# A change to a kernel

A Trainium2 kernel in raw Bass. Each change is traced through the code before it is run; then its result is given, and at the end why.

## The inputs

From the reference program:

~~~python
kernel_name = 'mk_cond_resid_d2_seqx_r2_36115d'
_drawn_inputs = setup_inputs
def setup_inputs(seed: int=0):
    np.random.seed(seed)
    _w = jnp.asarray
    def _rec_inputs():
        import jax
        import jax.numpy as jnp
        _rk = jax.random.key(seed)
        x = -7.109e-05 + 0.9999 * jax.random.normal(jax.random.fold_in(_rk, 1), (32, 128, 1024), jnp.float32)
        _lenS = 128 - jax.random.randint(jax.random.fold_in(_rk, 7), (32,), 0, max(1, 128 // 4) + 1, jnp.int32)
        _lenS2 = 128 - jax.random.randint(jax.random.fold_in(_rk, 8), (32,), 0, max(1, 128 // 4) + 1, jnp.int32)
        itok_B_1_198 = jax.random.randint(jax.random.fold_in(_rk, 11), (32,), 1, 199, jnp.int32)
        cond_1 = jax.random.uniform(jax.random.fold_in(_rk, 12), (32, 1), jnp.float32, 0.0, 1.37214)
        return (x, itok_B_1_198, cond_1)
    x, itok_B_1_198, cond_1 = _rec_inputs()
    def _L0_cond_setup():
        import jax, jax.numpy as jnp
        import numpy as np
        B, C, T = (128, 128, 1024)
        S, D = (200, 128)
        key = jax.random.key(seed)
        k1, k2, k3 = jax.random.split(key, 3)
        x = jax.random.normal(k1, (B, C, T), dtype=jnp.float32)
        conditions = jax.random.randint(k2, (B,), 0, S, dtype=jnp.int64)
        weights = jax.random.normal(k3, (S, C, D), dtype=jnp.float32) / jnp.sqrt(jnp.float32(C))
        return {'x': x, 'conditions': conditions, 'weights': weights}
    _L0_cond_all = _L0_cond_setup()
    _L0_cond_in = {k: v for k, v in _L0_cond_all.items() if k in ('weights',)}
    del _L0_cond_all
    def _L1_cond_setup():
        import jax, jax.numpy as jnp
        import numpy as np
        B, S, D_MODEL, NHEAD = (4, 1024, 1024, 16)
        HEAD_DIM = D_MODEL // NHEAD
        key = jax.random.key(seed)
        ks = jax.random.split(key, 6)
        scale = 1.0 / np.sqrt(D_MODEL)
        return {'hidden_states': jax.random.normal(ks[0], (B, S, D_MODEL), dtype=jnp.float32), 'attention_precision': jax.random.uniform(ks[1], (B, 1, 1), dtype=jnp.float32, minval=0.5, maxval=2.0), 'Wq': jax.random.normal(ks[2], (D_MODEL, D_MODEL), dtype=jnp.float32) * scale, 'Wk': jax.random.normal(ks[3], (D_MODEL, D_MODEL), dtype=jnp.float32) * scale, 'Wv': jax.random.normal(ks[4], (D_MODEL, D_MODEL), dtype=jnp.float32) * scale, 'Wo': jax.random.normal(ks[5], (D_MODEL, D_MODEL), dtype=jnp.float32) * scale}
    _L1_cond_all = _L1_cond_setup()
    _L1_cond_in = {k: v for k, v in _L1_cond_all.items() if k in ('Wq', 'Wk', 'Wv', 'Wo')}
    del _L1_cond_all
    return {'x': x, 'itok_B_1_198': itok_B_1_198, 'cond_1': cond_1, 'L0_cond_weights': _L0_cond_in['weights'], 'L1_cond_Wq': _L1_cond_in['Wq'], 'L1_cond_Wk': _L1_cond_in['Wk'], 'L1_cond_Wv': _L1_cond_in['Wv'], 'L1_cond_Wo': _L1_cond_in['Wo']}
def setup_inputs(seed=0):
    import zlib
    import numpy as np
    out = dict(_drawn_inputs(seed))
    spreads = {}
    factors = {}
    for name, (base, spread) in spreads.items():
        noise = np.random.default_rng([zlib.crc32(name.encode()), seed]).standard_normal(out[name].shape)
        drawn = base * np.exp(spread * noise) if base else spread * noise
        out[name] = jnp.asarray(drawn.astype(out[name].dtype))
    for name, factor in factors.items():
        out[name] = (out[name] * factor).astype(out[name].dtype)
    return out
~~~

## The kernel

This version passes the check below.

~~~python
from contextlib import ExitStack
import numpy as np
import concourse.bass as bass
from concourse import mybir
B, S, D, H, HD = 32, 128, 1024, 16, 64
GB = 4
NG = B // GB
T = GB * S
DC = D // 128
NC = 4
NW = 200
NEG = -3.0e38
def cond_attention(nc, x, idx, cond, w0, wq, wk, wv, wo, mask_d, ident_d, out):
    f32, f32r, i32 = mybir.dt.float32, mybir.dt.float32r, mybir.dt.int32
    ACT, ALU, AX = mybir.ActivationFunctionType, mybir.AluOpType, mybir.AxisListType.X
    pe, act, dve, pool, sp = nc.tensor, nc.scalar, nc.vector, nc.gpsimd, nc.sync
    x1_d = nc.dram_tensor("x1_scratch", [B, 128, D], f32).ap()
    xt_d = nc.dram_tensor("xt_scratch", [NG, 128, DC * T], f32).ap()
    at_d = nc.dram_tensor("at_scratch", [NG, 128, DC * T], f32).ap()
    ctx = ExitStack()
    with ctx:
        def sb(name, shape, dt=f32):
            return ctx.enter_context(nc.sbuf_tensor("t_" + name, shape, dt))
        def pb(name):
            return ctx.enter_context(nc.psum_tensor("p_" + name, [128, 512], f32))
        def sem(name):
            return ctx.enter_context(nc.semaphore(name))
        WH = [sb(f"WH{n}", [128, DC, 512], f32r) for n in range(3)]
        WL = [sb(f"WL{n}", [128, DC, 512], f32r) for n in range(3)]
        XH = sb("XH", [128, DC, T], f32r)
        XL = sb("XL", [128, DC, T], f32r)
        XS = sb("XS", [128, DC, T])
        VH = sb("VH", [128, GB, 512], f32r)
        VL = sb("VL", [128, GB, 512], f32r)
        QH = sb("QH", [128, T], f32r)
        QL = sb("QL", [128, T], f32r)
        KH = sb("KH", [128, GB, 256], f32r)
        KL = sb("KL", [128, GB, 256], f32r)
        xr = sb("xr", [128, D])
        xh = sb("xh", [128, 512], f32r)
        xl = sb("xl", [128, 512], f32r)
        wr = sb("wr", [128, 128])
        wh = sb("wh", [128, 128], f32r)
        wl = sb("wl", [128, 128], f32r)
        WR = [sb(f"WR{n}", [128, 512]) for n in range(2)]
        SS = [sb(f"SS{n}", [128, 2, 128]) for n in range(2)]
        PP = [sb(f"PP{n}", [128, 2, 128]) for n in range(2)]
        PTH = [sb(f"PTH{n}", [128, 2, 128], f32r) for n in range(2)]
        PTL = [sb(f"PTL{n}", [128, 2, 128], f32r) for n in range(2)]
        AT = [sb(f"AT{n}", [128, T]) for n in range(2)]
        mask = sb("mask", [128, 128])
        ident = sb("ident", [128, 128])
        beta = sb("beta", [128, B])
        ix = sb("ix", [1, B], i32)
        ix2 = sb("ix2", [1, B], i32)
        st = sb("st", [128, 2, 8])
        PJ = [pb("PJ0"), pb("PJ1")]
        SC = [pb("SC0"), pb("SC1")]
        PT = [pb("PT0"), pb("PT1")]
        PV = pb("PV")
        LP = pb("LP")
        class Count:
            def __init__(self, name):
                self.sem, self.n = sem(name), 0
            def done(self, ins, by=1):
                ins.then_inc(self.sem, by)
                self.n += by
                return (self.sem, self.n)
        c_pe, c_act, c_dve = Count("pe_done"), Count("act_done"), Count("dve_done")
        waited = {}
        def wait(eng, *marks):
            for m in marks:
                if m is None:
                    continue
                key = (id(eng), id(m[0]))
                if waited.get(key, 0) < m[1]:
                    waited[key] = m[1]
                    eng.wait_ge(m[0], m[1])
        def PE(ins):
            return c_pe.done(ins)
        def A(ins):
            return c_act.done(ins)
        def V(ins):
            return c_dve.done(ins)
        l_x, l_w, l_xs = Count("load_x"), Count("load_w0"), Count("load_xs")
        l_xsb = [Count(f"load_xs_b{b}") for b in range(GB)]
        l_wr = [Count(f"load_wr{n}") for n in range(2)]
        l_c = [Count(f"load_c{n}") for n in range(4)]
        l_x1 = [Count(f"load_x1_{n}") for n in range(2)]
        s_x1, s_xt = Count("store_x1"), Count("store_xt")
        s_at = [Count(f"store_at{n}") for n in range(2)]
        s_out = [Count(f"store_out{n}") for n in range(2)]
        def split(dst_h, dst_l, src, src_ready, dst_free, before=None):
            wait(act, *src_ready, *dst_free)
            mh = A(act.activation(dst_h, src, ACT.Copy))
            wait(dve, *src_ready, *dst_free, mh)
            ml = V(dve.tensor_tensor(dst_l, src, dst_h.bitcast(f32), ALU.subtract))
            return mh, ml
        m_mask = l_c[0].done(sp.dma_start(mask[:], mask_d), 16)
        m_ident = l_c[1].done(sp.dma_start(ident[:], ident_d), 16)
        m_ix = l_c[2].done(sp.dma_start(ix[:], idx), 16)
        m_b = l_c[3].done(sp.dma_start(beta[:], cond.to_broadcast([128, B])), 16)
        wait(dve, m_ix)
        m = V(dve.tensor_scalar(ix2[:], ix[:], 0, NW, ALU.is_lt, ALU.mult))
        wait(dve, m)
        m = V(dve.tensor_tensor(ix[:], ix[:], ix2[:], ALU.add))
        wait(dve, m)
        m_ix = V(dve.tensor_scalar(ix2[:], ix[:], 0, NW - 1, ALU.max, ALU.min))
        wait(dve, m_b)
        m_beta = V(dve.tensor_scalar(beta[:], beta[:], 4.0, None, ALU.min))
        m_kz = V(dve.memset(KH[:].bitcast(f32), 0.0))
        m_kz = V(dve.memset(KL[:].bitcast(f32), 0.0))
        free_wr = [[], []]
        w_ready = [[None] * DC for _ in range(3)]
        w_free = [[] for _ in range(3)]
        n_wr = [0]
        def load_weight(slot, src, half, d):
            n = n_wr[0] % 2
            n_wr[0] += 1
            wait(sp, *free_wr[n])
            loaded = l_wr[n].done(sp.dma_start(WR[n][:], src[d * 128:(d + 1) * 128, half * 512:(half + 1) * 512]), 16)
            def finish():
                ms = split(WH[slot][:, d, :], WL[slot][:, d, :], WR[n][:], [loaded], w_free[slot])
                free_wr[n] = list(ms)
                w_ready[slot][d] = ms
            return finish
        todo = []
        place = [0]
        order = [0]
        def at(p, stage):
            order[0] += 1
            todo.append((max(p, place[0]), order[0], stage))
        def hook():
            place[0] += 1
            while True:
                ready = [t for t in todo if t[0] <= place[0]]
                if not ready:
                    return
                t = min(ready)
                todo.remove(t)
                t[2]()
        def weights_at(p, slot, src, half, every=2, lag=3):
            for d in range(DC):
                def start(d=d, p=p):
                    fin = load_weight(slot, src, half, d)
                    at(p + every * d + lag, fin)
                at(p + every * d, start)
        L = dict(x_free=[], w_free=[], h_free=[], lp_free=[])
        xs_free = []
        xs_ready = [[] for _ in range(GB)]
        def layer0(g, b, p, step=3):
            bb = g * GB + b
            box = {}
            def load():
                wait(sp, *L["x_free"])
                box["x"] = l_x.done(sp.dma_start(xr[:], x[bb]), 16)
                wait(sp, m_ix, *L["w_free"])
                r = sp.value_load(ix2[0:1, bb:bb + 1], min_val=0, max_val=NW - 1)
                box["w"] = l_w.done(sp.dma_start(wr[:], w0[bass.ds(r, 1), :, :].rearrange("o c d -> (o c) d")), 16)
            def split_w():
                box["ws"] = split(wh[:], wl[:], wr[:], [box["w"]], L["w_free"])
                box["x1"], box["st"], box["tp"] = [None, None], [None, None], [None, None]
            def half_a(h):
                c = slice(h * 512, (h + 1) * 512)
                box["xs"] = split(xh[:], xl[:], xr[:, c], [box["x"]], L["h_free"])
                wait(pe, *box["ws"], *box["xs"], *L["lp_free"])
                pe.matmul(LP[:], wh[:], xh[:], start=True, stop=False)
                pe.matmul(LP[:], wh[:], xl[:], start=False, stop=False)
                mm = PE(pe.matmul(LP[:], wl[:], xh[:], start=False, stop=True))
                L["h_free"] = [mm]
                wait(dve, mm)
                box["x1"][h] = V(dve.tensor_tensor(xr[:, c], LP[:], xr[:, c], ALU.add))
                L["lp_free"] = [box["x1"][h]]
                if h == 1:
                    L["w_free"] = [mm]
                    wait(sp, *box["x1"])
                    box["st"] = s_x1.done(sp.dma_start(x1_d[bb], xr[:]), 16)
            def half_b(h):
                wait(pe, box["x1"][h], m_ident)
                for k in range(4):
                    t = h * 4 + k
                    mm = pe.transpose(LP[:, k * 128:(k + 1) * 128], xr[:, t * 128:(t + 1) * 128], ident[:])
                mm = PE(mm)
                wait(act, mm, *xs_free)
                ev = A(act.activation(XS[:, h * 4:h * 4 + 4, b * 128:(b + 1) * 128],
                                      LP[:].rearrange("p (k s) -> p k s", k=4), ACT.Copy))
                L["lp_free"] = [ev]
                xs_ready[b].append(ev)
                if h == 1:
                    L["x_free"] = [mm, box["st"]]
                    if b == GB - 1:
                        wait(sp, *[m for r in xs_ready for m in r])
                        box["xt"] = s_xt.done(sp.dma_start(xt_d[g], XS[:].rearrange("p d t -> p (d t)")), 16)
                        st_xt.append(box["xt"])
            at(p, load)
            at(p + 2 * step, split_w)
            at(p + 2 * step, lambda: half_a(0))
            at(p + 3 * step, lambda: half_b(0))
            at(p + 4 * step, lambda: half_a(1))
            at(p + 5 * step, lambda: half_b(1))
        st_xt = []
        x_ready = [[None] * GB for _ in range(DC)]
        def split_xt(d, free):
            ready = [m for r in xs_ready for m in r]
            ms = split(XH[:, d, :], XL[:, d, :], XS[:, d, :], ready, free)
            for b in range(GB):
                x_ready[d][b] = ms
            return ms
        def reload_xs(src, g, marks, extra=()):
            wait(sp, *marks, *extra)
            m = l_xs.done(sp.dma_start(XS[:].rearrange("p d t -> p (d t)"), src[g]), 16)
            for b in range(GB):
                xs_ready[b][:] = [m]
        nblk = [0]
        pj_free = [[], []]
        def block(lhs, rhs, ready, per_chunk=None):
            n = nblk[0] % 2
            nblk[0] += 1
            wait(pe, *pj_free[n])
            for d in range(DC):
                wait(pe, *ready(d))
                (lh, ll), (rh, rl) = lhs(d), rhs(d)
                pe.matmul(PJ[n][:], lh, rh, start=(d == 0), stop=False)
                pe.matmul(PJ[n][:], lh, rl, start=False, stop=False)
                mm = pe.matmul(PJ[n][:], ll, rh, start=False, stop=(d == DC - 1))
                mark = None
                if per_chunk or d == DC - 1:
                    mark = PE(mm)
                if per_chunk:
                    per_chunk(d, mark)
                hook()
            return n, mark
        v_ready, v_free = [None] * GB, [[] for _ in range(GB)]
        q_ready, k_ready = [None], [None]
        q_free, k_free = [[]], [[]]
        def row_block(slot, b):
            cols = slice(b * 128, (b + 1) * 128)
            return block(lambda d: (XH[:, d, cols], XL[:, d, cols]),
                         lambda d: (WH[slot][:, d, :], WL[slot][:, d, :]),
                         lambda d: [*w_ready[slot][d], *x_ready[d][b]])
        def col_block(slot, c, per_chunk=None):
            cols = slice(c * 128, (c + 1) * 128)
            return block(lambda d: (WH[slot][:, d, cols], WL[slot][:, d, cols]),
                         lambda d: (XH[:, d, :], XL[:, d, :]),
                         lambda d: [*w_ready[slot][d], *[m for b in range(GB) for m in x_ready[d][b]]],
                         per_chunk)
        def v_block(b):
            n, mm = row_block(2, b)
            v_ready[b] = split(VH[:, b, :], VL[:, b, :], PJ[n][:], [mm], v_free[b])
            pj_free[n] = list(v_ready[b])
            w_free[2] = [mm]
        def q_block(g, c):
            n, mm = col_block(0, c)
            w_free[0] = [mm]
            wait(dve, mm, m_beta)
            pj = PJ[n][:].rearrange("p (b s) -> p b s", b=GB)
            sc = V(dve.tensor_tensor(pj, pj, beta[:, g * GB:(g + 1) * GB].unsqueeze(2).to_broadcast([128, GB, 128]), ALU.mult))
            q_ready[0] = split(QH[:], QL[:], PJ[n][:], [sc], q_free[0])
            pj_free[n] = list(q_ready[0])
        def k_block(c, per_chunk=None):
            n, mm = col_block(1, c, per_chunk)
            w_free[1] = [mm]
            pj = PJ[n][:].rearrange("p (b s) -> p b s", b=GB)
            ms = []
            for h in range(2):
                r, k = slice(64 * h, 64 * h + 64), slice(128 * h, 128 * h + 128)
                wait(act, mm, m_kz, *k_free[0])
                mh = A(act.activation(KH[r, :, k], pj[r], ACT.Copy))
                wait(dve, mh, mm, *k_free[0])
                ml = V(dve.tensor_tensor(KL[r, :, k], pj[r], KH[r, :, k].bitcast(f32), ALU.subtract))
                ms += [mh, ml]
            k_ready[0] = ms
            pj_free[n] = list(ms)
        sc_free, pt_free = [[], []], [[], []]
        pv_free = [[]]
        ss_free, pp_free, pth_free = [[], []], [[], []], [[], []]
        at_free = [[], []]
        n_at = [0]
        at_done = [[] for _ in range(NG)]
        def attention(g, ph, c, p0, places=(0, 2, 4, 6), lags=(3, 4, 6)):
            an = n_at[0] % 2
            n_at[0] += 1
            ev = []
            def unit(u):
                z, o = u % 2, (u % 2) * 256
                box = {}
                bank = SC[z]
                def scores():
                    cols = slice(u * 128, (u + 1) * 128)
                    wait(pe, *q_ready[0], *k_ready[0], *sc_free[z])
                    pe.matmul(bank[:, 0:256], QH[:, cols], KH[:, u, :], start=True, stop=False)
                    pe.matmul(bank[:, 0:256], QH[:, cols], KL[:, u, :], start=False, stop=False)
                    mm = PE(pe.matmul(bank[:, 0:256], QL[:, cols], KH[:, u, :], start=False, stop=True))
                    if u == GB - 1:
                        q_free[0], k_free[0] = [mm], [mm]
                    wait(dve, mm, m_mask, *ss_free[z])
                    ms = V(dve.scalar_tensor_tensor(
                        out=SS[z][:], in0=bank[:, 0:256].rearrange("p (h k) -> p h k", h=2), scalar=HD ** -0.5,
                        in1=mask[:].unsqueeze(1).to_broadcast([128, 2, 128]), op0=ALU.mult, op1=ALU.add))
                    sc_free[z] = [ms]
                    wait(dve, ms)
                    mx = V(dve.tensor_reduce(st[:, z, 0:2], SS[z][:], AX, ALU.max, negate=True))
                    wait(act, mx, *pp_free[z])
                    for h in range(2):
                        me = A(act.activation(PP[z][:, h, :], SS[z][:, h, :], ACT.Exp, bias=st[:, z, h:h + 1],
                                              scale=1.0, accum_out=st[:, z, 2 + h:3 + h]))
                    ss_free[z] = [me]
                    box["e"] = me
                def norm():
                    wait(dve, box["e"])
                    m = V(dve.reciprocal(st[:, z, 4:6], st[:, z, 2:4]))
                    wait(dve, m)
                    box["n"] = V(dve.tensor_tensor(PP[z][:], PP[z][:],
                                                   st[:, z, 4:6].unsqueeze(2).to_broadcast([128, 2, 128]), ALU.mult))
                def turn():
                    wait(pe, box["n"], m_ident, *pt_free[z])
                    pe.transpose(PT[z][:, 0:128], PP[z][:, 0, :], ident[:])
                    mm = PE(pe.transpose(PT[z][:, 128:256], PP[z][:, 1, :], ident[:]))
                    pp_free[z] = [mm]
                    pt = PT[z][:, 0:256].rearrange("p (h k) -> p h k", h=2)
                    box["p"] = split(PTH[z][:], PTL[z][:], pt, [mm], pth_free[z])
                    pt_free[z] = list(box["p"])
                def values():
                    cc = slice(c * 128, (c + 1) * 128)
                    wait(pe, *box["p"], *v_ready[u], *pv_free[0])
                    out_ = PV[:, o:o + 256]
                    pe.matmul(out_, VH[:, u, cc], PTH[z][:].rearrange("p h k -> p (h k)"), start=True, stop=False)
                    pe.matmul(out_, VH[:, u, cc], PTL[z][:].rearrange("p h k -> p (h k)"), start=False, stop=False)
                    mm = PE(pe.matmul(out_, VL[:, u, cc], PTH[z][:].rearrange("p h k -> p (h k)"), start=False, stop=True))
                    pth_free[z] = [mm]
                    v_free[u] = [mm]
                    if u % 2:
                        pv = PV[:].rearrange("p (u h k) -> p u h k", u=2, h=2)
                        dst = AT[an][:].rearrange("p (b s) -> p b s", b=GB)[:, u - 1:u + 1, :]
                        wait(act, mm, *at_free[an])
                        e0 = A(act.activation(dst[0:64], pv[0:64, :, 0, :], ACT.Copy))
                        wait(dve, mm, *at_free[an])
                        e1 = V(dve.tensor_copy(dst[64:128], pv[64:128, :, 1, :]))
                        ev.extend([e0, e1])
                        pv_free[0] = [e0, e1]
                    if u == GB - 1:
                        wait(sp, *ev)
                        j = ph * NC + c
                        m = s_at[an].done(sp.dma_start(at_d[g][:, j * T:(j + 1) * T], AT[an][:]), 16)
                        at_free[an] = [m]
                        at_done[g].append(m)
                p = p0 + places[u]
                at(p, scores)
                at(p + lags[0], norm)
                at(p + lags[1], turn)
                at(p + lags[2], values)
            for u in range(GB):
                unit(u)
        def run_until_empty(limit):
            while any(t[0] <= limit for t in todo):
                hook()
        for b in range(GB):
            layer0(0, b, b * 6, step=1)
        weights_at(1, 2, wv, 0)
        run_until_empty(40)
        for d in range(DC):
            split_xt(d, [])
        weights_at(place[0] + 1, 0, wq, 0)
        weights_at(place[0] + 17, 1, wk, 0)
        for ph in range(2):
            for g in range(NG):
                last = g == NG - 1
                base = place[0]
                if ph == 0 and not last:
                    xs_free = [m for d in range(DC) for m in x_ready[d][0]] + st_xt[-1:]
                    for b in range(GB):
                        xs_ready[b][:] = []
                        layer0(g + 1, b, base + 4 + 20 * b)
                elif ph == 0:
                    reload_xs(xt_d, 0, [m for d in range(DC) for m in x_ready[d][0]], st_xt)
                elif not last:
                    reload_xs(xt_d, g + 1, [m for d in range(DC) for m in x_ready[d][0]])
                else:
                    reload_xs(at_d, 0, [m for d in range(DC) for m in x_ready[d][0]], at_done[0])
                for b in range(GB):
                    v_block(b)
                if last:
                    if ph == 0:
                        weights_at(place[0] + 2, 2, wv, 1)
                    else:
                        weights_at(place[0] + 2, 2, wo, 0)
                for c in range(NC):
                    q_block(g, c)
                    if c == NC - 1 and last:
                        weights_at(place[0] + 2, 0, wq if ph == 0 else wo, 1)
                    k_block(c, (lambda d, m: split_xt(d, [m])) if c == NC - 1 else None)
                    attention(g, ph, c, place[0] + 2)
                if last and ph == 0:
                    weights_at(place[0] + 12, 1, wk, 1)
        OX = [xr, WR[0]]
        X1B = [VH, VL]
        ox_free = [[], []]
        ob_free = [[], []]
        xsb_free = [[] for _ in range(GB)]
        x1t = [sb_ for sb_ in (xr[:, 0:512], xr[:, 512:1024])]
        obt = [AT[0], AT[1]]
        x1_free = [L["x_free"], L["x_free"]]
        o_free = [at_free, at_free]
        n_out = [0]
        finals = []
        for b in range(GB):
            xs_ready[b][:] = []
        m_split0 = [m for d in range(DC) for m in x_ready[d][0]]
        def xs_batch(g, b, marks):
            wait(sp, *marks, *at_done[g])
            src = at_d[g].rearrange("p (d t) -> p d t", d=DC)[:, :, b * 128:(b + 1) * 128]
            m = l_xsb[b].done(sp.dma_start(XS[:, :, b * 128:(b + 1) * 128], src), 16)
            xs_ready[b][:] = [m]
        for b in range(GB):
            xs_batch(1, b, m_split0)
        for g in range(NG):
            for b in range(GB):
                bb = g * GB + b
                for half, slot in ((0, 2), (1, 0)):
                    i = n_out[0] % 2
                    n_out[0] += 1
                    wait(sp, *x1_free[i], (s_x1.sem, s_x1.n))
                    ld = l_x1[i].done(sp.dma_start(x1t[i], x1_d[bb][:, half * 512:(half + 1) * 512]), 16)
                    n, mm = row_block(slot, b)
                    o = obt[i]
                    wait(dve, mm, ld, *(ob_free[i] or at_free[i]))
                    ev = V(dve.tensor_tensor(o[:], PJ[n][:], x1t[i], ALU.add))
                    pj_free[n] = [ev]
                    x1_free[i] = [ev]
                    wait(sp, ev)
                    m = s_out[i].done(sp.dma_start(out[bb][:, half * 512:(half + 1) * 512], o[:]), 16)
                    ob_free[i] = [m]
                if g + 1 < NG:
                    ms = []
                    cols = slice(b * 128, (b + 1) * 128)
                    ms = split(XH[:, :, cols], XL[:, :, cols], XS[:, :, cols], xs_ready[b], [mm])
                    for d in range(DC):
                        x_ready[d][b] = ms
                    if g + 2 < NG:
                        xs_batch(g + 2, b, ms)
        for c in s_out + s_at + [s_x1, s_xt]:
            wait(sp, (c.sem, c.n))
_OUT = ((B, S, D), "float32")
def kernel(x, itok_B_1_198, cond_1, L0_cond_weights, L1_cond_Wq, L1_cond_Wk, L1_cond_Wv, L1_cond_Wo):
    import concourse.bacc as bacc
    from concourse.bass_utils import run_bass_kernel_spmd
    f = np.float32
    rows = np.arange(128)
    arrays = {
        "x": np.ascontiguousarray(x),
        "idx": np.ascontiguousarray(itok_B_1_198).reshape(1, B),
        "cond": np.ascontiguousarray(cond_1).reshape(1, B),
        "w0": np.ascontiguousarray(L0_cond_weights),
        "wq": np.ascontiguousarray(np.asarray(L1_cond_Wq).T),
        "wk": np.ascontiguousarray(np.asarray(L1_cond_Wk).T),
        "wv": np.ascontiguousarray(np.asarray(L1_cond_Wv).T),
        "wo": np.ascontiguousarray(np.asarray(L1_cond_Wo).T),
        "mask": np.where(rows[None, :] <= rows[:, None], f(0), f(NEG)).astype(f),
        "ident": np.eye(128, dtype=f),
    }
    nc = bacc.Bacc("TRN2", target_bir_lowering=False, num_devices=1)
    args = [nc.dram_tensor(n, a.shape, mybir.dt.from_np(a.dtype), kind="ExternalInput").ap() for n, a in arrays.items()]
    out = nc.dram_tensor("out", _OUT[0], mybir.dt.from_np(np.dtype(_OUT[1])), kind="ExternalOutput").ap()
    cond_attention(nc, *args, out)
    r = run_bass_kernel_spmd(nc, [arrays], core_ids=[0])
    return r.results[0]["out"]
~~~

## The check

Each version is built for the chip and then run in the instruction-level simulator with its race detector on. The run must end, and the outputs must be finite and agree with the reference within bounds. A version can fail by a data race, a semaphore race, a deadlock, NaN or inf, wrong values, a read of memory that it has not written, or a refusal by the build. The simulator fills memory that was never written with NaN and refuses most reads of bytes that still belong to an earlier tile.

## Change 1, to the kernel above

~~~diff
--- before.py
+++ after.py
@@ -36,15 +36,15 @@
         QL = sb("QL", [128, T], f32r)
         KH = sb("KH", [128, GB, 256], f32r)
         KL = sb("KL", [128, GB, 256], f32r)
-        xr = sb("xr", [128, D])
+        xr = [sb(f"xr{n}", [128, D]) for n in range(2)]
         xh = sb("xh", [128, 512], f32r)
         xl = sb("xl", [128, 512], f32r)
-        wr = sb("wr", [128, 128])
+        wr = [sb(f"wr{n}", [128, 128]) for n in range(2)]
         wh = sb("wh", [128, 128], f32r)
         wl = sb("wl", [128, 128], f32r)
-        WR = [sb(f"WR{n}", [128, 512]) for n in range(2)]
+        WR = [sb(f"WR{n}", [128, 512]) for n in range(3)]
         SS = [sb(f"SS{n}", [128, 2, 128]) for n in range(2)]
-        PP = [sb(f"PP{n}", [128, 2, 128]) for n in range(2)]
+        PP = [sb(f"PP{n}", [128, 2, 128]) for n in range(4)]
         PTH = [sb(f"PTH{n}", [128, 2, 128], f32r) for n in range(2)]
         PTL = [sb(f"PTL{n}", [128, 2, 128], f32r) for n in range(2)]
         AT = [sb(f"AT{n}", [128, T]) for n in range(2)]
@@ -53,7 +53,7 @@
         beta = sb("beta", [128, B])
         ix = sb("ix", [1, B], i32)
         ix2 = sb("ix2", [1, B], i32)
-        st = sb("st", [128, 2, 8])
+        st = sb("st", [128, GB, 8])
         PJ = [pb("PJ0"), pb("PJ1")]
         SC = [pb("SC0"), pb("SC1")]
         PT = [pb("PT0"), pb("PT1")]
@@ -82,15 +82,18 @@
             return c_act.done(ins)
         def V(ins):
             return c_dve.done(ins)
-        l_x, l_w, l_xs = Count("load_x"), Count("load_w0"), Count("load_xs")
+        l_xs = Count("load_xs")
+        l_x = [Count(f"load_x{n}") for n in range(2)]
+        l_w = [Count(f"load_w{n}") for n in range(2)]
         l_xsb = [Count(f"load_xs_b{b}") for b in range(GB)]
-        l_wr = [Count(f"load_wr{n}") for n in range(2)]
+        l_wr = [Count(f"load_wr{n}") for n in range(3)]
         l_c = [Count(f"load_c{n}") for n in range(4)]
         l_x1 = [Count(f"load_x1_{n}") for n in range(2)]
-        s_x1, s_xt = Count("store_x1"), Count("store_xt")
+        s_xt = Count("store_xt")
+        s_x1 = [Count(f"store_x1_{n}") for n in range(2)]
         s_at = [Count(f"store_at{n}") for n in range(2)]
         s_out = [Count(f"store_out{n}") for n in range(2)]
-        def split(dst_h, dst_l, src, src_ready, dst_free, before=None):
+        def split(dst_h, dst_l, src, src_ready, dst_free):
             wait(act, *src_ready, *dst_free)
             mh = A(act.activation(dst_h, src, ACT.Copy))
             wait(dve, *src_ready, *dst_free, mh)
@@ -110,12 +113,12 @@
         m_beta = V(dve.tensor_scalar(beta[:], beta[:], 4.0, None, ALU.min))
         m_kz = V(dve.memset(KH[:].bitcast(f32), 0.0))
         m_kz = V(dve.memset(KL[:].bitcast(f32), 0.0))
-        free_wr = [[], []]
+        free_wr = [[], [], []]
         w_ready = [[None] * DC for _ in range(3)]
         w_free = [[] for _ in range(3)]
         n_wr = [0]
         def load_weight(slot, src, half, d):
-            n = n_wr[0] % 2
+            n = n_wr[0] % 3
             n_wr[0] += 1
             wait(sp, *free_wr[n])
             loaded = l_wr[n].done(sp.dma_start(WR[n][:], src[d * 128:(d + 1) * 128, half * 512:(half + 1) * 512]), 16)
@@ -145,65 +148,72 @@
                     fin = load_weight(slot, src, half, d)
                     at(p + every * d + lag, fin)
                 at(p + every * d, start)
-        L = dict(x_free=[], w_free=[], h_free=[], lp_free=[])
-        xs_free = []
+        x_free, w0_free = [[], []], [[], []]
+        h_free, wh_free, lp_free = [[]], [[]], [[]]
+        xs_free = [[] for _ in range(GB)]
         xs_ready = [[] for _ in range(GB)]
-        def layer0(g, b, p, step=3):
-            bb = g * GB + b
-            box = {}
+        def layer0(g, b, load_p, p, step=3):
+            bb, z = g * GB + b, b % 2
+            xb, wb = xr[z], wr[z]
+            box = {"x1": [None, None]}
             def load():
-                wait(sp, *L["x_free"])
-                box["x"] = l_x.done(sp.dma_start(xr[:], x[bb]), 16)
-                wait(sp, m_ix, *L["w_free"])
+                wait(sp, *x_free[z])
+                box["x"] = l_x[z].done(sp.dma_start(xb[:], x[bb]), 16)
+                wait(sp, m_ix, *w0_free[z])
                 r = sp.value_load(ix2[0:1, bb:bb + 1], min_val=0, max_val=NW - 1)
-                box["w"] = l_w.done(sp.dma_start(wr[:], w0[bass.ds(r, 1), :, :].rearrange("o c d -> (o c) d")), 16)
+                box["w"] = l_w[z].done(sp.dma_start(wb[:], w0[bass.ds(r, 1), :, :].rearrange("o c d -> (o c) d")), 16)
             def split_w():
-                box["ws"] = split(wh[:], wl[:], wr[:], [box["w"]], L["w_free"])
-                box["x1"], box["st"], box["tp"] = [None, None], [None, None], [None, None]
+                box["ws"] = split(wh[:], wl[:], wb[:], [box["w"]], wh_free[0])
+                w0_free[z] = list(box["ws"])
             def half_a(h):
                 c = slice(h * 512, (h + 1) * 512)
-                box["xs"] = split(xh[:], xl[:], xr[:, c], [box["x"]], L["h_free"])
-                wait(pe, *box["ws"], *box["xs"], *L["lp_free"])
+                xs = split(xh[:], xl[:], xb[:, c], [box["x"]], h_free[0])
+                wait(pe, *box["ws"], *xs, *lp_free[0])
                 pe.matmul(LP[:], wh[:], xh[:], start=True, stop=False)
                 pe.matmul(LP[:], wh[:], xl[:], start=False, stop=False)
                 mm = PE(pe.matmul(LP[:], wl[:], xh[:], start=False, stop=True))
-                L["h_free"] = [mm]
+                h_free[0] = [mm]
                 wait(dve, mm)
-                box["x1"][h] = V(dve.tensor_tensor(xr[:, c], LP[:], xr[:, c], ALU.add))
-                L["lp_free"] = [box["x1"][h]]
+                box["x1"][h] = V(dve.tensor_tensor(xb[:, c], LP[:], xb[:, c], ALU.add))
+                lp_free[0] = [box["x1"][h]]
                 if h == 1:
-                    L["w_free"] = [mm]
+                    wh_free[0] = [mm]
                     wait(sp, *box["x1"])
-                    box["st"] = s_x1.done(sp.dma_start(x1_d[bb], xr[:]), 16)
+                    box["st"] = s_x1[z].done(sp.dma_start(x1_d[bb], xb[:]), 16)
             def half_b(h):
                 wait(pe, box["x1"][h], m_ident)
                 for k in range(4):
                     t = h * 4 + k
-                    mm = pe.transpose(LP[:, k * 128:(k + 1) * 128], xr[:, t * 128:(t + 1) * 128], ident[:])
+                    mm = pe.transpose(LP[:, k * 128:(k + 1) * 128], xb[:, t * 128:(t + 1) * 128], ident[:])
                 mm = PE(mm)
-                wait(act, mm, *xs_free)
+                wait(act, mm, *xs_free[b])
                 ev = A(act.activation(XS[:, h * 4:h * 4 + 4, b * 128:(b + 1) * 128],
                                       LP[:].rearrange("p (k s) -> p k s", k=4), ACT.Copy))
-                L["lp_free"] = [ev]
+                lp_free[0] = [ev]
                 xs_ready[b].append(ev)
                 if h == 1:
-                    L["x_free"] = [mm, box["st"]]
+                    x_free[z] = [mm, box["st"]]
                     if b == GB - 1:
                         wait(sp, *[m for r in xs_ready for m in r])
-                        box["xt"] = s_xt.done(sp.dma_start(xt_d[g], XS[:].rearrange("p d t -> p (d t)")), 16)
-                        st_xt.append(box["xt"])
-            at(p, load)
-            at(p + 2 * step, split_w)
-            at(p + 2 * step, lambda: half_a(0))
-            at(p + 3 * step, lambda: half_b(0))
-            at(p + 4 * step, lambda: half_a(1))
-            at(p + 5 * step, lambda: half_b(1))
+                        st_xt.append(s_xt.done(sp.dma_start(xt_d[g], XS[:].rearrange("p d t -> p (d t)")), 16))
+            at(load_p, load)
+            at(p, split_w)
+            at(p, lambda: half_a(0))
+            at(p + step, lambda: half_b(0))
+            at(p + 2 * step, lambda: half_a(1))
+            at(p + 3 * step, lambda: half_b(1))
         st_xt = []
         x_ready = [[None] * GB for _ in range(DC)]
         def split_xt(d, free):
             ready = [m for r in xs_ready for m in r]
             ms = split(XH[:, d, :], XL[:, d, :], XS[:, d, :], ready, free)
             for b in range(GB):
+                x_ready[d][b] = ms
+            return ms
+        def split_xt_batch(b, free):
+            cols = slice(b * 128, (b + 1) * 128)
+            ms = split(XH[:, :, cols], XL[:, :, cols], XS[:, :, cols], xs_ready[b], free)
+            for d in range(DC):
                 x_ready[d][b] = ms
             return ms
         def reload_xs(src, g, marks, extra=()):
@@ -213,7 +223,7 @@
                 xs_ready[b][:] = [m]
         nblk = [0]
         pj_free = [[], []]
-        def block(lhs, rhs, ready, per_chunk=None):
+        def block(lhs, rhs, ready):
             n = nblk[0] % 2
             nblk[0] += 1
             wait(pe, *pj_free[n])
@@ -223,13 +233,10 @@
                 pe.matmul(PJ[n][:], lh, rh, start=(d == 0), stop=False)
                 pe.matmul(PJ[n][:], lh, rl, start=False, stop=False)
                 mm = pe.matmul(PJ[n][:], ll, rh, start=False, stop=(d == DC - 1))
-                mark = None
-                if per_chunk or d == DC - 1:
-                    mark = PE(mm)
-                if per_chunk:
-                    per_chunk(d, mark)
+                if d == DC - 1:
+                    mm = PE(mm)
                 hook()
-            return n, mark
+            return n, mm
         v_ready, v_free = [None] * GB, [[] for _ in range(GB)]
         q_ready, k_ready = [None], [None]
         q_free, k_free = [[]], [[]]
@@ -238,27 +245,29 @@
             return block(lambda d: (XH[:, d, cols], XL[:, d, cols]),
                          lambda d: (WH[slot][:, d, :], WL[slot][:, d, :]),
                          lambda d: [*w_ready[slot][d], *x_ready[d][b]])
-        def col_block(slot, c, per_chunk=None):
+        def col_block(slot, c):
             cols = slice(c * 128, (c + 1) * 128)
             return block(lambda d: (WH[slot][:, d, cols], WL[slot][:, d, cols]),
                          lambda d: (XH[:, d, :], XL[:, d, :]),
-                         lambda d: [*w_ready[slot][d], *[m for b in range(GB) for m in x_ready[d][b]]],
-                         per_chunk)
-        def v_block(b):
+                         lambda d: [*w_ready[slot][d], *[m for b in range(GB) for m in x_ready[d][b]]])
+        def v_block(b, later):
             n, mm = row_block(2, b)
-            v_ready[b] = split(VH[:, b, :], VL[:, b, :], PJ[n][:], [mm], v_free[b])
-            pj_free[n] = list(v_ready[b])
             w_free[2] = [mm]
-        def q_block(g, c):
-            n, mm = col_block(0, c)
+            def empty():
+                v_ready[b] = split(VH[:, b, :], VL[:, b, :], PJ[n][:], [mm], v_free[b])
+                pj_free[n] = list(v_ready[b])
+            if later:
+                at(place[0] + later, empty)
+            else:
+                empty()
+        def q_empty(g, n, mm):
             w_free[0] = [mm]
             wait(dve, mm, m_beta)
             pj = PJ[n][:].rearrange("p (b s) -> p b s", b=GB)
             sc = V(dve.tensor_tensor(pj, pj, beta[:, g * GB:(g + 1) * GB].unsqueeze(2).to_broadcast([128, GB, 128]), ALU.mult))
             q_ready[0] = split(QH[:], QL[:], PJ[n][:], [sc], q_free[0])
             pj_free[n] = list(q_ready[0])
-        def k_block(c, per_chunk=None):
-            n, mm = col_block(1, c, per_chunk)
+        def k_empty(n, mm):
             w_free[1] = [mm]
             pj = PJ[n][:].rearrange("p (b s) -> p b s", b=GB)
             ms = []
@@ -271,13 +280,41 @@
                 ms += [mh, ml]
             k_ready[0] = ms
             pj_free[n] = list(ms)
+        def last_blocks(g, c):
+            banks = [nblk[0] % 2, (nblk[0] + 1) % 2]
+            nblk[0] += 2
+            cols = slice(c * 128, (c + 1) * 128)
+            def step(slot, d):
+                n = banks[slot]
+                if d == 0:
+                    wait(pe, *pj_free[n])
+                wait(pe, *w_ready[slot][d], *[m for b in range(GB) for m in x_ready[d][b]])
+                lh, ll, rh, rl = WH[slot][:, d, cols], WL[slot][:, d, cols], XH[:, d, :], XL[:, d, :]
+                pe.matmul(PJ[n][:], lh, rh, start=(d == 0), stop=False)
+                pe.matmul(PJ[n][:], lh, rl, start=False, stop=False)
+                mm = pe.matmul(PJ[n][:], ll, rh, start=False, stop=(d == DC - 1))
+                if slot == 1:
+                    mm = PE(mm)
+                    split_xt(d, [mm])
+                elif d == DC - 1:
+                    mm = PE(mm)
+                hook()
+                return mm
+            for i in range(DC + 2):
+                if i < DC:
+                    mm = step(0, i)
+                    if i == DC - 1:
+                        q_empty(g, banks[0], mm)
+                if i >= 2:
+                    mm = step(1, i - 2)
+            k_empty(banks[1], mm)
         sc_free, pt_free = [[], []], [[], []]
         pv_free = [[]]
-        ss_free, pp_free, pth_free = [[], []], [[], []], [[], []]
+        ss_free, pp_free, pth_free = [[], []], [[] for _ in range(GB)], [[], []]
         at_free = [[], []]
         n_at = [0]
         at_done = [[] for _ in range(NG)]
-        def attention(g, ph, c, p0, places=(0, 2, 4, 6), lags=(3, 4, 6)):
+        def attention(g, ph, c, p0, places=(0, 2, 4, 6), lags=(4, 6, 8)):
             an = n_at[0] % 2
             n_at[0] += 1
             ev = []
@@ -299,24 +336,24 @@
                         in1=mask[:].unsqueeze(1).to_broadcast([128, 2, 128]), op0=ALU.mult, op1=ALU.add))
                     sc_free[z] = [ms]
                     wait(dve, ms)
-                    mx = V(dve.tensor_reduce(st[:, z, 0:2], SS[z][:], AX, ALU.max, negate=True))
-                    wait(act, mx, *pp_free[z])
+                    mx = V(dve.tensor_reduce(st[:, u, 0:2], SS[z][:], AX, ALU.max, negate=True))
+                    wait(act, mx, *pp_free[u])
                     for h in range(2):
-                        me = A(act.activation(PP[z][:, h, :], SS[z][:, h, :], ACT.Exp, bias=st[:, z, h:h + 1],
-                                              scale=1.0, accum_out=st[:, z, 2 + h:3 + h]))
+                        me = A(act.activation(PP[u][:, h, :], SS[z][:, h, :], ACT.Exp, bias=st[:, u, h:h + 1],
+                                              scale=1.0, accum_out=st[:, u, 2 + h:3 + h]))
                     ss_free[z] = [me]
                     box["e"] = me
                 def norm():
                     wait(dve, box["e"])
-                    m = V(dve.reciprocal(st[:, z, 4:6], st[:, z, 2:4]))
+                    m = V(dve.reciprocal(st[:, u, 4:6], st[:, u, 2:4]))
                     wait(dve, m)
-                    box["n"] = V(dve.tensor_tensor(PP[z][:], PP[z][:],
-                                                   st[:, z, 4:6].unsqueeze(2).to_broadcast([128, 2, 128]), ALU.mult))
+                    box["n"] = V(dve.tensor_tensor(PP[u][:], PP[u][:],
+                                                   st[:, u, 4:6].unsqueeze(2).to_broadcast([128, 2, 128]), ALU.mult))
                 def turn():
                     wait(pe, box["n"], m_ident, *pt_free[z])
-                    pe.transpose(PT[z][:, 0:128], PP[z][:, 0, :], ident[:])
-                    mm = PE(pe.transpose(PT[z][:, 128:256], PP[z][:, 1, :], ident[:]))
-                    pp_free[z] = [mm]
+                    pe.transpose(PT[z][:, 0:128], PP[u][:, 0, :], ident[:])
+                    mm = PE(pe.transpose(PT[z][:, 128:256], PP[u][:, 1, :], ident[:]))
+                    pp_free[u] = [mm]
                     pt = PT[z][:, 0:256].rearrange("p (h k) -> p h k", h=2)
                     box["p"] = split(PTH[z][:], PTL[z][:], pt, [mm], pth_free[z])
                     pt_free[z] = list(box["p"])
@@ -351,94 +388,87 @@
                 at(p + lags[2], values)
             for u in range(GB):
                 unit(u)
-        def run_until_empty(limit):
-            while any(t[0] <= limit for t in todo):
-                hook()
-        for b in range(GB):
-            layer0(0, b, b * 6, step=1)
-        weights_at(1, 2, wv, 0)
-        run_until_empty(40)
-        for d in range(DC):
-            split_xt(d, [])
-        weights_at(place[0] + 1, 0, wq, 0)
-        weights_at(place[0] + 17, 1, wk, 0)
+        FIRST = 6
+        layer0(0, 0, 0, 2, step=1)
+        weights_at(1, 2, wv, 0, every=1, lag=2)
+        for b in range(1, GB):
+            layer0(0, b, 1 if b == 1 else 8 * b - 4, FIRST + 8 * b - 7, step=2)
+        weights_at(FIRST + 4, 0, wq, 0)
+        weights_at(FIRST + 21, 1, wk, 0)
+        while place[0] < FIRST:
+            hook()
         for ph in range(2):
             for g in range(NG):
-                last = g == NG - 1
+                first, last = ph == 0 and g == 0, g == NG - 1
                 base = place[0]
+                xs_read = [m for d in range(DC) for m in (x_ready[d][0] or ())]
                 if ph == 0 and not last:
-                    xs_free = [m for d in range(DC) for m in x_ready[d][0]] + st_xt[-1:]
+                    if not first:
+                        for b in range(GB):
+                            xs_free[b] = xs_read + st_xt[-1:]
+                            xs_ready[b][:] = []
+                            layer0(g + 1, b, base + 2 + 18 * b, base + 8 + 18 * b)
+                elif ph == 0:
+                    reload_xs(xt_d, 0, xs_read, st_xt)
+                elif not last:
+                    reload_xs(xt_d, g + 1, xs_read)
+                else:
+                    reload_xs(at_d, 0, xs_read, at_done[0])
+                for b in range(GB):
+                    if first:
+                        xs_free[b] = split_xt_batch(b, [])
+                    v_block(b, 4 if b == 0 and not first else 0)
+                if first:
                     for b in range(GB):
+                        xs_free[b] = [*xs_free[b], *st_xt]
                         xs_ready[b][:] = []
-                        layer0(g + 1, b, base + 4 + 20 * b)
-                elif ph == 0:
-                    reload_xs(xt_d, 0, [m for d in range(DC) for m in x_ready[d][0]], st_xt)
-                elif not last:
-                    reload_xs(xt_d, g + 1, [m for d in range(DC) for m in x_ready[d][0]])
-                else:
-                    reload_xs(at_d, 0, [m for d in range(DC) for m in x_ready[d][0]], at_done[0])
-                for b in range(GB):
-                    v_block(b)
+                        layer0(1, b, place[0] + 1 + 11 * b, place[0] + 4 + 11 * b, step=2)
                 if last:
-                    if ph == 0:
-                        weights_at(place[0] + 2, 2, wv, 1)
-                    else:
-                        weights_at(place[0] + 2, 2, wo, 0)
-                for c in range(NC):
-                    q_block(g, c)
-                    if c == NC - 1 and last:
-                        weights_at(place[0] + 2, 0, wq if ph == 0 else wo, 1)
-                    k_block(c, (lambda d, m: split_xt(d, [m])) if c == NC - 1 else None)
+                    weights_at(place[0] + 2, 2, *((wv, 1) if ph == 0 else (wo, 0)))
+                for c in range(NC - 1):
+                    n, mm = col_block(0, c)
+                    q_empty(g, n, mm)
+                    n, mm = col_block(1, c)
+                    k_empty(n, mm)
                     attention(g, ph, c, place[0] + 2)
+                last_blocks(g, NC - 1)
+                attention(g, ph, NC - 1, place[0] + 2)
+                if last:
+                    weights_at(place[0] + 2, 0, *((wq, 1) if ph == 0 else (wo, 1)))
                 if last and ph == 0:
-                    weights_at(place[0] + 12, 1, wk, 1)
-        OX = [xr, WR[0]]
-        X1B = [VH, VL]
-        ox_free = [[], []]
-        ob_free = [[], []]
-        xsb_free = [[] for _ in range(GB)]
-        x1t = [sb_ for sb_ in (xr[:, 0:512], xr[:, 512:1024])]
-        obt = [AT[0], AT[1]]
-        x1_free = [L["x_free"], L["x_free"]]
-        o_free = [at_free, at_free]
-        n_out = [0]
-        finals = []
-        for b in range(GB):
-            xs_ready[b][:] = []
-        m_split0 = [m for d in range(DC) for m in x_ready[d][0]]
+                    weights_at(place[0] + 18, 1, wk, 1)
+        x1_free = [x_free[0], x_free[1]]
+        o_free = [[], []]
+        n_out = 0
+        xs_read = [m for d in range(DC) for m in x_ready[d][0]]
+        stored_x1 = [(c.sem, c.n) for c in s_x1]
         def xs_batch(g, b, marks):
             wait(sp, *marks, *at_done[g])
-            src = at_d[g].rearrange("p (d t) -> p d t", d=DC)[:, :, b * 128:(b + 1) * 128]
-            m = l_xsb[b].done(sp.dma_start(XS[:, :, b * 128:(b + 1) * 128], src), 16)
-            xs_ready[b][:] = [m]
+            cols = slice(b * 128, (b + 1) * 128)
+            src = at_d[g].rearrange("p (d t) -> p d t", d=DC)[:, :, cols]
+            xs_ready[b][:] = [l_xsb[b].done(sp.dma_start(XS[:, :, cols], src), 16)]
         for b in range(GB):
-            xs_batch(1, b, m_split0)
+            xs_batch(1, b, xs_read)
         for g in range(NG):
             for b in range(GB):
                 bb = g * GB + b
                 for half, slot in ((0, 2), (1, 0)):
-                    i = n_out[0] % 2
-                    n_out[0] += 1
-                    wait(sp, *x1_free[i], (s_x1.sem, s_x1.n))
-                    ld = l_x1[i].done(sp.dma_start(x1t[i], x1_d[bb][:, half * 512:(half + 1) * 512]), 16)
+                    i = n_out % 2
+                    n_out += 1
+                    cols = slice(half * 512, (half + 1) * 512)
+                    wait(sp, *x1_free[i], *stored_x1)
+                    loaded = l_x1[i].done(sp.dma_start(xr[i][:, 0:512], x1_d[bb][:, cols]), 16)
                     n, mm = row_block(slot, b)
-                    o = obt[i]
-                    wait(dve, mm, ld, *(ob_free[i] or at_free[i]))
-                    ev = V(dve.tensor_tensor(o[:], PJ[n][:], x1t[i], ALU.add))
-                    pj_free[n] = [ev]
-                    x1_free[i] = [ev]
+                    wait(dve, mm, loaded, *(o_free[i] or at_free[i]))
+                    ev = V(dve.tensor_tensor(AT[i][:], PJ[n][:], xr[i][:, 0:512], ALU.add))
+                    pj_free[n], x1_free[i] = [ev], [ev]
                     wait(sp, ev)
-                    m = s_out[i].done(sp.dma_start(out[bb][:, half * 512:(half + 1) * 512], o[:]), 16)
-                    ob_free[i] = [m]
+                    o_free[i] = [s_out[i].done(sp.dma_start(out[bb][:, cols], AT[i][:]), 16)]
                 if g + 1 < NG:
-                    ms = []
-                    cols = slice(b * 128, (b + 1) * 128)
-                    ms = split(XH[:, :, cols], XL[:, :, cols], XS[:, :, cols], xs_ready[b], [mm])
-                    for d in range(DC):
-                        x_ready[d][b] = ms
+                    ms = split_xt_batch(b, [mm])
                     if g + 2 < NG:
                         xs_batch(g + 2, b, ms)
-        for c in s_out + s_at + [s_x1, s_xt]:
+        for c in [*s_out, *s_at, *s_x1, s_xt]:
             wait(sp, (c.sem, c.n))
 _OUT = ((B, S, D), "float32")
 def kernel(x, itok_B_1_198, cond_1, L0_cond_weights, L1_cond_Wq, L1_cond_Wk, L1_cond_Wv, L1_cond_Wo):
~~~

### Trace

1. The diff, hunk by hunk.
- `xr` and `wr` become two buffers, `WR` three, `PP` four; `st` grows to GB rows.
- `l_x`, `l_w`, `s_x1` become one semaphore per buffer; `l_wr` has three.
- `split` loses an unused parameter; `load_weight` rotates modulo 3.
- `layer0` takes `load_p` and uses buffer `b % 2`; `xs_free` is per batch; `split_xt_batch` is new.
- `block` loses `per_chunk`. `v_block` may delay its evacuation; `q_empty` and `k_empty` are cut out of the old blocks.
- `last_blocks` interleaves the last Q and K blocks over both PJ banks.
- Attention indexes `PP`/`st` by `u`, with lags (4, 6, 8).
- Prologue, group loop and tail are rescheduled; the `weights_at` into slot 0 moves to after `last_blocks`.

2. Does SBUF still fit? KiB per partition: WH and WL 96, XH/XL/XS 48, VH/VL 16, QH/QL 4, KH/KL 8, xr 8, xh/xl 4, wr 1, wh/wl 1, WR 6, SS 2, PP 4, PTH/PTL 4, AT 4, mask and ident 1. That is 207 KiB = 211968 bytes; beta, ix, ix2 and st add 4 × 128, giving 212480. The Trainium skill's SBUF page gives about 208 KiB usable. It fits by a few hundred bytes, with any further builder reservation unprinted.

3. Prologue. Batch 0 runs at places 2 to 5. Start d of wv is at 1+d and its finish at 3+d. `v_block(0)` begins at place 6 and traces chunk d at 6+d, so every `w_ready[2][d]` is set. Batches 1, 2, 3 end at 13, 21, 29; their `split_xt_batch` calls come at 14, 22, 30. Wq finishes by 27 and Q starts at 38; wk finishes by 44 and K starts at 46. No `None` is unpacked.

4. Is a WR slot refilled before its split? In wv, load d comes at place 1+d, and the finish of load d-3 came at place d, setting `free_wr[n]`. With every=2, a slot returns 6 places later against a finish lag of 3. The line `wait(sp, *free_wr[n])` therefore sees the right marks.

5. Layer 0 buffers. Load of group 0 batch 2 is at 12, after `x_free[0] = [mm, box["st"]]` at 5; batch 3 loads at 20, after 13. Group 1 runs 42–48, 53–59, 64–70, 75–81, without interleaving on LP or `wh`. Group 0's `xt_d` store is traced at 29, so `xs_free[b] = [*xs_free[b], *st_xt]` includes it. Later groups end at base+71, and `last_blocks` starts at base+80. Each DMA semaphore has its earlier transfer consumed before reuse.

6. `last_blocks`. At i, chunk i of Q is issued, then chunk i-2 of K, then `split_xt(i-2)` frees on K's mark. Matmuls complete in program order on TensorE, so that mark covers Q's read of the same chunk. `q_empty` comes after 13 hooks, and the preceding attention's last `scores` needs only 8. `QH` is safe.

7. Attention. Relative to its start, scores come at 0, 2, 4, 6, turns at 6, 8, 10, 12, values at 8, 10, 12, 14. Turn 2 (10) follows values 0 (8), so `pth_free[0]` is current. `PP[u]` next gets written 16 places on, after its turn at 6+2u.

8. Can the next group overwrite VH too early? With P the place after `last_blocks`, values u is at P+10+2u. `v_block(0)` ends at P+8, but its evacuation is delayed to P+12. Batch 1 evacuates at P+16, against values 1 at P+12. The bank of batch 0 is next taken at P+16, after `pj_free` was set.

9. Is each moved weight load finished before its use? In phase 0, wq finishes at P+5+2d, at most P+19, and Q starts at P+32; wk finishes by P+35 and K starts at P+40. Both hold.

10. The same question for `(wo, 1)` in the final group of phase 1. `weights_at(place[0] + 2, 0, ...)` puts start d at P+2+2d and finish d at P+5+2d. The tail has no V blocks in front: `row_block(2, 0)` covers P to P+8, then `row_block(0, 0)` traces chunk d when place is P+8+d.
- d=0: finish P+5, use P+8. d=3: finish P+11, use P+11, in time.
- d=4: finish P+13, use P+12, late. d=7: finish P+19, use P+15, late.
Before the change, this load was placed ahead of the 8-hook K block, so finish 7 came at P+11.

11. What do late chunks read? `w_ready[0][4]` still holds the marks of wq half 1, so the build does not fail. PE reads `WH[0][:, 4, :]` with wq in it.

12. Is the late write at least ordered after that read? Finish 4 runs in the hook just after chunk 4 and waits `w_free[0]`, which `q_empty` set to the last Q block's mark. The tail never updates `w_free[0]`. Its other wait is `loaded`, a DMA started at P+10, before chunk 4 is traced at P+12. Could another PE mark order it? Attention c=3 puts turn 2 and values 1 at P+12, before chunk 4 is issued; turn 3 comes at P+14, after finish 4 is on the ACT and DVE queues. Chunk 4 itself increments nothing. Thus nothing orders PE's reads of `WH[0][:, 4, :]` and `WL[0][:, 4, :]` against ACT's and DVE's writes.

13. Turn 3 at P+14 happens to order finish 5 after chunk 5, so that chunk would simply use stale weights: `out[0][:, 512:1024]` would also be numerically wrong.

14. The remaining tail closes: `xs_batch` waits on `at_done[g]`, and group 7's last attention is traced by P+16, long before `xs_batch(7, ...)`. The `xr[i]` loads wait on `x_free` and all x1 stores.

15. Weighing: the unordered access to chunk 4 of slot 0 follows from the emitted waits on every schedule, and the detector meets it during the run. Wrong values would show only when the output is compared. The forecast is a data race on `WH[0]`/`WL[0]` at the start of the output projection.

Verdict before the run: it fails with a data race (chance of passing: 4 in 100).

### Result

The version failed with a data race.

~~~text
RaceCondition: Single-core race (core 0)
WRITE(t_WH0) without proper synchronization with prior op READ(t_WH0) which is PE instruction #7135, but this WRITE is only synchronized with PE instructions through #7132.
Prior Instruction I-17096 :  PE Matmult out=[dt.float32@p_PJ1_set:[[512, 128], [1, 512]]] in=[dt.float32r@t_WH0_set+2048:[[4096, 128], [1, 512]], dt.float32r@t_XL_set+2048:[[4096, 128], [1, 128]]] start_tensor_calc=False stop_tensor_calc=False tile_size=(128, 128) tile_position=(0, 0) 
Current Instruction I-17098 : ACT Activation wait:S[load_wr0]>=336 out=[dt.float32r@t_WH0_set+2048:[[4096, 128], [1, 512]]] in=[dt.float32@t_WR0_set:[[512, 128], [1, 512]], 0, 1, 0] func=ActivationFunctionType.Copy  update:S[act_done]++1
~~~

## Trying a fix

Steps 10 to 12 found this: `t_WH0_set+2048` is chunk 4 (4 × 512), read by PE into `p_PJ1_set`; `load_wr0>=336` marks slot 0's 21st load, number 60, `wo` chunk 4. Each finish must be traced before its chunk; denser loads supply that and keep `last_blocks`.

~~~diff
--- before.py
+++ after.py
@@ -435,5 +435,5 @@
                 attention(g, ph, NC - 1, place[0] + 2)
                 if last:
-                    weights_at(place[0] + 2, 0, *((wq, 1) if ph == 0 else (wo, 1)))
+                    weights_at(place[0] + 2, 0, *((wq, 1) if ph == 0 else (wo, 1)), every=1, lag=2)
                 if last and ph == 0:
                     weights_at(place[0] + 18, 1, wk, 1)
~~~

Start d falls at P+2+d and finish d at P+4+d, ahead of its use at P+8+d. A WR slot returns at P+5+d, after that finish, so `free_wr` is current. All writes follow the last Q mark in `w_free[0]`. In phase 0, wq ends at P+11, before wk's loads at P+18. No space is added. The remaining risk is a second fault in the tail, though its AT, XS and `xr` waits recount as closed. Chance of passing: 92 in 100.

The patched version passed the check.

The pass confirms that the denser schedule closes the race. The patched version was not run on a chip. It cures the fault: chunk 4 now waits for its own `wo` marks, and `last_blocks` stays. It gives up the two-place spacing of these loads, in phase 0 too, where step 9 had found the old spacing sufficient; no run tested that part alone.

## Why change 1 failed

A wait orders only against marks that exist when it is traced. Each entry of a list such as `w_ready[0]` must be refilled before the chunk that uses it is traced, because `block` calls `ready(d)` chunk by chunk. Before the change, the K block traced after the `weights_at` call gave the finishes that room.

A chip would be harmed (not run): by the code, chunks 4 to 7 are multiplied without waiting for `wo`. The Trainium skill's architecture page says engines run in parallel and synchronize only through semaphores.

The trace in hindsight. The forecast of a data race was right. Steps 10 to 12 decided it, and they hold. Step 12's remark that turn 2 and values 1 precede chunk 4 fits a write synchronized with PE only up to an earlier instruction.

The space question of step 2 is settled, since the version was built and reached the detector. The stale weights of step 13 were not seen in a run, because the race stopped it first. By the code chunks 6 and 7 are stale as well as 5, while chunk 4, which races, may read either. The patched version traces every finish of this load before its chunk and has no such stale read. The `WL[0]` half of the race follows from the same waits but is not named by the message.

To carry over. When a change moves a staged weight load past other blocks in a kernel that issues work by place, recount for every chunk the place of its finish against the place of its first use, the last use after the loop included. A ready list that still holds the old marks lets the build succeed and the read go ahead of its write.
